# A change to a kernel

A Trainium2 kernel in raw Bass. Each change is traced through the code before it is run; then its result is given, and at the end why.

## The inputs

From the reference program:

~~~python
kernel_name = 'mk_macaron_d1_jaxref_r4_a1d12e'
_drawn_inputs = setup_inputs
def setup_inputs(seed: int=0):
    np.random.seed(seed)
    _w = jnp.asarray
    def _L0_attn_setup():
        import jax, jax.numpy as jnp
        import numpy as np
        D_MODEL = 512
        key = jax.random.key(seed)
        kx, kw, kb = jax.random.split(key, 3)
        B, T, D = (4, 1024, D_MODEL)
        x = jax.random.normal(kx, (B, T, D), dtype=jnp.float32)
        scale = 1.0 / np.sqrt(D)
        W = jax.random.uniform(kw, (D, 3 * D), dtype=jnp.float32, minval=-scale, maxval=scale)
        b = jax.random.uniform(kb, (3 * D,), dtype=jnp.float32, minval=-scale, maxval=scale)
        return {'x': x, 'W': W, 'b': b}
    _L0_attn_in = _L0_attn_setup()
    def _L0_ffn_setup():
        import jax, jax.numpy as jnp
        import numpy as np
        EPS = 1e-06
        Q_B = 128.0
        def layer_norm(x):
            mean = jnp.mean(x, axis=-1, keepdims=True)
            var = jnp.var(x, axis=-1, keepdims=True)
            return (x - mean) / jnp.sqrt(var + EPS)
        def absmax_quant(x):
            gamma = jnp.max(jnp.abs(x), axis=-1, keepdims=True)
            x_hat = jnp.clip(x * Q_B / gamma, -Q_B + EPS, Q_B - EPS)
            return x_hat * gamma / Q_B
        def ternarize_weights(w):
            gamma = jnp.mean(jnp.abs(w))
            return jnp.sign(jnp.round(w / (gamma + EPS))) * gamma
        def bitlinear(x, w):
            xn = layer_norm(x)
            x_hat = xn + jax.lax.stop_gradient(absmax_quant(xn) - xn)
            w_hat = w + jax.lax.stop_gradient(ternarize_weights(w) - w)
            return jnp.einsum('bsd,od->bso', x_hat, w_hat)
        key = jax.random.key(seed)
        k1, k2, k3 = jax.random.split(key, 3)
        B, S, D = (4, 512, 512)
        x = jax.random.normal(k1, (B, S, D), dtype=jnp.float32)
        w_fc = jax.random.normal(k2, (4 * D, D), dtype=jnp.float32) / np.sqrt(D)
        w_proj = jax.random.normal(k3, (D, 4 * D), dtype=jnp.float32) / np.sqrt(4 * D)
        return {'x': x, 'w_fc': w_fc, 'w_proj': w_proj}
    _L0_ffn_in = _L0_ffn_setup()
    _d = {'L0_attn_x': _L0_attn_in['x'], 'L0_attn_W': _L0_attn_in['W'], 'L0_attn_b': _L0_attn_in['b'], 'L0_ffn_w_fc': _L0_ffn_in['w_fc'], 'L0_ffn_w_proj': _L0_ffn_in['w_proj']}
    _x0 = _d['L0_attn_x']
    _d['L0_attn_x'] = jax.random.normal(jax.random.fold_in(jax.random.key(seed), 1), (2, 2048, 512), dtype=_x0.dtype)
    del _x0
    return _d
def setup_inputs(seed=0):
    import zlib
    import numpy as np
    out = dict(_drawn_inputs(seed))
    spreads = {}
    factors = {'L0_attn_b': 8.0}
    for name, (base, spread) in spreads.items():
        noise = np.random.default_rng([zlib.crc32(name.encode()), seed]).standard_normal(out[name].shape)
        drawn = base * np.exp(spread * noise) if base else spread * noise
        out[name] = jnp.asarray(drawn.astype(out[name].dtype))
    for name, factor in factors.items():
        out[name] = (out[name] * factor).astype(out[name].dtype)
    return out
~~~

## The kernel

This version passes the check below. Parts that the changes do not touch are left out, as marked.

~~~python
from contextlib import ExitStack
import concourse.bass as bass
from concourse import mybir
F32 = mybir.dt.float32
F16 = mybir.dt.float16
F8 = mybir.dt.float8e4
ALU = mybir.AluOpType
ACT = mybir.ActivationFunctionType
AX = mybir.AxisListType
P = 128
EPS_LN = 1e-5
EPS_BIT = 1e-6
# ... lines 13 to 18 left out
def wait(eng, sem, value):
    if isinstance(value, int) and value <= 0:
        return
    eng.wait_ge(sem, value)
def macaron_kernel(nc, x, WT, W, b, wfT, wpT, out):
    NB, T, D = x.shape
    F = wfT.shape[1]
    DC = D // P
    FB = F // P
    SUB = 4
    TOK = SUB * P
    NT = NB * T // TOK
    TPB = T // TOK
    RING = 4
    LAG = 4
    STEPS = FB
    NS = NT * SUB
    x_v = x.rearrange("b (s p) d -> p (b s) d", p=P)
    out_v = out.rearrange("b (s p) d -> p (b s) d", p=P)
# ... lines 38 to 40 left out
    W_v = W.rearrange("(c p) n -> p c n", p=P)
    b_v = b.rearrange("(c p) -> p c", p=P)
    with ExitStack() as ctx:
        def sb(name, shape, dt=F32):
            return ctx.enter_context(nc.sbuf_tensor(name, shape, dt))
        def sem(name):
            return ctx.enter_context(nc.semaphore(name))
# ... lines 48 to 55 stand in the diff
        Gacc = sb("Gacc", [P, DC, D])
        acc1 = sb("acc1", [P, TOK])
        acc2 = sb("acc2", [P, TOK])
        Tsum = sb("Tsum", [P, D])
        SB = sb("SB", [P, 2, D])
        Srow, Brow = SB[:, 0, :], SB[:, 1, :]
        ones32 = sb("ones32", [P, P])
        ones16 = sb("ones16", [P, P], F16)
        id32 = sb("id32", [P, P])
        id16 = sb("id16", [P, P], F16)
        scratch = sb("scratch", [P, 10240])
# ... lines 67 to 75 stand in the diff
        ub = region(9216, 1024).rearrange("p (r t) -> p r t", r=2)
# ... lines 77 to 84 stand in the diff
        low16 = SB[:].rearrange("p j d -> p (j d)").bitcast(F16).rearrange("p (s d) -> p s d", d=D)
        wf_st = X[:, 4 * SUB:8 * SUB, :].rearrange("p (c s) d -> p c (s d)", c=DC)
        wp_st = [X[:, 2 * SUB:4 * SUB, :], region(2048, 4096).rearrange("p (c d) -> p c d", d=D)]
        WT_st = X[:, 4 * SUB:6 * SUB, :]
        ut = region(4096, 2048, F16).rearrange("p (r h d) -> p r h d", r=4, h=2)
        def small(name, *shape):
            return sb(name, [P, *shape])
# ... lines 92 to 113 left out
        diag = sb("diag", [P, 2, 4, P])
        def bank(name):
            return ctx.enter_context(nc.psum_tensor(name, [P, 512], F32))
        H = [bank("H0"), bank("H1")]
        A = [bank(f"A{s}") for s in range(SUB)]
        S = [bank("S0"), bank("S1")]
        QB = S + H
        s_x = [sem(f"x_loaded{t}") for t in range(NT)]
        s_wf = [sem(f"wf_loaded{c}") for c in range(DC)]
        s_wp = [sem(f"wp_loaded{c}") for c in range(4)]
        s_WT, s_b = sem("WT_loaded"), sem("b_loaded")
        s_wst = [sem("Wchunk_loaded0"), sem("Wchunk_loaded1")]
        out_stored = sem("out_stored")
        const_ready = sem("const_ready")
        abs_dve, abs_act = sem("abs_dve"), sem("abs_act")
        total_ready = sem("total_ready")
        scal = sem("scalars_chain")
        thr_f = sem("thr_f")
        low_ready = sem("mask_ready")
        tern_f, tern_p = sem("tern_f"), sem("tern_p")
        tsum_ready, tsum_saved = sem("tsum_ready"), sem("tsum_saved")
        u_chain, u_scale, u_hi, u_lo, u_ready = (
            sem(n) for n in ("u_chain", "u_scale", "u_hi", "u_lo", "u_transposed"))
        u_saved = [sem("u_saved0"), sem("u_saved1")]
        ln_stat, ln_aggr, ln_pre, ln_pow, ln_r, ln_v, ln_hi, ln_lo = (
# ... lines 139 to 145 stand in the diff
        acc_hi, acc_lo, k_ready = sem("acc_hi"), sem("acc_lo"), sem("k_ready")
        stat_ready, post_step, post_pre, post_pow, p_sub, x_pre, x_sub = (
# ... lines 148 to 155 stand in the diff
                             "s_pow", "s_diag", "s_row", "s_saved"))
        mw_prod, mw_ready = sem("mu_W_product"), sem("mu_W_sum")
        qt, red_saved = sem("quad_term"), sem("red_saved")
        thr_p, sc_chain, sc_one = sem("thr_p"), sem("sc_chain"), sem("sc_one")
        POST = 8
        QN = 1 + 3 * (DC - 1)
        RC = 15
        block = ctx.enter_context(nc.Block())
        @block.sync
        def _(sp):
# ... lines 166 to 171 stand in the diff
            for c in range(4):
                sp.dma_start(wp_st[c // 2][:, 4 * (c % 2):4 * (c % 2) + 4, :],
                             wp_v[:, 4 * c:4 * c + 4, :]).then_inc(s_wp[c], 16)
# ... lines 175 to 180 stand in the diff
            load_x(7)
# ... lines 182 to 204 stand in the diff
                sp.dma_start(out_v[:, r, :], X[:, r, :]).then_inc(out_stored, 16)
            sp.wait_ge(out_stored, 16 * (NT - 1 + SUB))
        @block.gpsimd
        def _(pool):
            nc.gpsimd.memset(half[:], -0.5).then_inc(const_ready, 1)
            nc.gpsimd.memset(ones32[:], 1.0).then_inc(const_ready, 1)
            nc.gpsimd.memset(ones16[:], 1.0).then_inc(const_ready, 1)
            nc.gpsimd.memset(id32[:], 0.0).then_inc(const_ready, 1)
            nc.gpsimd.memset(id16[:], 0.0).then_inc(const_ready, 1)
            pool.wait_ge(const_ready, 5)
            for m in (id32, id16):
                nc.gpsimd.affine_select(out=m[:], in_=m[:], compare_op=ALU.not_equal, fill=1.0, base=0,
                                        pattern=[[-1, P]], channel_multiplier=1).then_inc(const_ready, 1)
            def rsqrt(dst, src, pre, done, k, per=1):
                pool.wait_ge(pre, per * (k + 1))
                nc.gpsimd.tensor_tensor(dst[:], src[:], half[:], ALU.pow).then_inc(done, 1)
            def tile(n, gram, nxt, with_q=False):
                for b in range(STEPS):
                    if b:
                        pool.wait_ge(gelu_done, FB * n + b + 1)
                        if b > 1:
                            pool.wait_ge(acc_one, (FB - 1) * n + b - 1)
                        nc.gpsimd.tensor_tensor(acc1[:], acc1[:] if b > 1 else gf[:, 0, :], gf[:, b % RING, :],
                                                ALU.add).then_inc(acc_one, 1)
                    if gram and b == 1:
                        rsqrt(pwA, veA, ln_pre["A"], ln_pow["A"], n - 1)
                    if nxt and b == (9 if with_q else 8):
                        rsqrt(pw, ve, ln_pre["F"], ln_pow["F"], n + 1)
                rsqrt(pwP, veP, post_pre, post_pow, n)
            def quad(o):
                for g in range(1, DC):
                    for i in range(3):
                        pool.wait_ge(mw_prod, 3 * (DC * o + g) + i + 1)
                        if g > 1:
                            pool.wait_ge(mw_ready, 3 * ((DC - 1) * o + g - 2) + i + 1)
                        nc.gpsimd.tensor_tensor(mu_sum[i], mu_sum[i], mu_term[i], ALU.add).then_inc(mw_ready, 1)
            rsqrt(pw, ve, ln_pre["F"], ln_pow["F"], 0)
            tile(0, False, True)
            for n in range(1, TPB + 1):
# ... lines 244 to 246 left out
            for n in range(TPB + 1, NT - 1):
# ... lines 248 to 250 left out
            quad(1)
            rsqrt(ip, prod, red_chain, s_pow, 1, RC)
            for n in range(NT + 1, NT + 3):
                tile(n, False, True, True)
            for n in range(NT + 3, 2 * NT - 1):
                tile(n, False, True, True)
# ... lines 257 to 275 stand in the diff
                pe.wait_ge(lo_done, FB * n + b + 1)
                if b == 0:
                    wait(pe, x_sub, SUB * n)
                for s in range(SUB):
                    for h in range(2):
                        last = nc.tensor.matmul(A[s][:], G2[:, b % LAG, h, s * P:(s + 1) * P], wp[:, b, :],
                                                start=(b == 0 and h == 0), stop=(b == FB - 1 and h == 1))
                    if b == FB - 1:
                        last.then_inc(p_sub, 1)
                if b < FB - 1:
                    last.then_inc(proj_done, 1)
            def gram(n, m, with_q):
                if m == 0:
                    pe.wait_ge(ln_lo["A"], SUB * n)
                if m < 2 and with_q:
                    pe.wait_ge(q_mul, SUB * (n - (NT - 1)) + 3 + m)
                if m >= 2:
                    pe.wait_ge(gram_saved, DC * (n - 1) + m - 1)
                w = D - m * P
                g = S[m % 2]
                for s in range(SUB):
                    for i, (l, r) in enumerate(((0, 0), (0, 1), (1, 0))):
                        last = nc.tensor.matmul(g[:, 0:w], hlA[:, l, s, m * P:(m + 1) * P],
                                                hlA[:, r, s, m * P:D],
                                                start=(s == 0 and i == 0), stop=(s == SUB - 1 and i == 2))
                if m == DC - 1:
                    for c in range(DC):
                        for s in range(SUB):
                            for h in range(2):
                                last = nc.tensor.matmul(g[:, 256 + c:257 + c], hlA[:, h, s, c * P:(c + 1) * P],
# ... lines 306 to 333 stand in the diff
                    if with_q and b in (1, 2):
                        q_product(n, b - 1)
                for b in range(LAG, STEPS):
                    if hooks:
                        hooks(b)
                    fc(n, b)
# ... lines 340 to 350 stand in the diff
                            pe.wait_ge(u_saved[1], 2 * n)
                        gram(n, b - 10, with_q)
                for i in range(SUB):
# ... lines 354 to 377 stand in the diff
                            last = nc.tensor.matmul(S[0][:, SUB * j + s:SUB * j + s + 1],
                                                    accp[:, j, h, s * P:(s + 1) * P], ones16[:, 0:1],
                                                    start=(h == 0), stop=(h == 1))
# ... lines 381 to 387 stand in the diff
                    k = 0
                    for i in range(DC - 1):
                        for j in range(i + 1, DC):
                            last = nc.tensor.transpose(ps[:, k * P:(k + 1) * P], GH[:, h, i, j * P:(j + 1) * P],
                                                       id16[:])
                            k += 1
                    last.then_inc(gt_ready, 1)
                for g in range(DC):
# ... lines 396 to 398 left out
                    for j, r in ((1, 0), (0, 1)):
                        r += 2 if g % 2 == 0 else 0
                        if g >= 2:
                            pe.wait_ge(gu_saved, 2 * (DC * o + g - 2) + r % 2 + 1)
                        for c in reversed(range(DC)) if g else range(DC):
                            first_c = DC - 1 if g else 0
                            last_c = DC - 1 - first_c
                            for i, (l, h) in enumerate(((0, 0), (0, 1), (1, 0))):
                                last = nc.tensor.matmul(QB[r][:], GH[:, l, c, m * P:(m + 1) * P], U[:, j, h, c, :],
                                                        start=(c == first_c and i == 0),
                                                        stop=(c == last_c and i == 2))
                        last.then_inc(gu_ready, 1)
                for r in (3, 4, 5, 0, 1, 2):
                    if r == 3:
                        pe.wait_ge(gu_saved, 2 * (DC * o + 2) + 2)
                        pe.wait_ge(mw_ready, 3 * (DC - 1) * (o + 1))
                    if r == 0:
                        pe.wait_ge(qd, QN * (o + 1))
                    a = sums[:, r, :] if r < 4 else more[:, r - 4, :]
                    for c in range(DC):
                        last = nc.tensor.matmul(H[0][:, DC * r + c:DC * r + c + 1], a[:, c * P:(c + 1) * P],
                                                ones32[:, 0:1], start=True, stop=True)
# ... lines 421 to 427 stand in the diff
                    for c in range(DC):
                        last = nc.tensor.matmul(S[j][:, c * P:(c + 1) * P], ones32[:], diag[:, j, c, :],
                                                start=True, stop=True)
# ... lines 431 to 438 stand in the diff
                             ).then_inc(total_ready, 1)
            def first(b):
                if b < 2 or b % 4 == 0:
                    pe.wait_ge(tern_f, b // 4 + 2 if b else 1)
                if b == 3:
                    pe.wait_ge(abs_act, 5)
                    pe.wait_ge(abs_dve, 4)
                    nc.tensor.matmul(A[0][:, 0:4], ones32[:], absum[:, 1, 0:4], start=True, stop=True
# ... lines 447 to 449 left out
                if b == 13:
                    pe.wait_ge(tern_p, 4)
                    for c in range(FB):
                        last = nc.tensor.matmul(S[1][:], ones16[:], wp[:, c, :], start=(c == 0),
                                                stop=(c == FB - 1))
                    last.then_inc(tsum_ready, 1)
# ... lines 456 to 462 stand in the diff
                        pe.wait_ge(u_lo, i + 1)
                        wait(pe, u_saved[i % 2], i // 2)
                        ps = S[i % 2][:].bitcast(F16).rearrange("p (h c t) -> p h c t", h=2, c=DC)
                        for h in range(2):
                            for c in range(DC):
                                last = nc.tensor.transpose(ps[:, h, c, :], ut[:, i % 4, h, c * P:(c + 1) * P],
                                                           id16[:])
                        last.then_inc(u_ready, 1)
# ... lines 471 to 473 left out
            for n in range(3, TPB + 1):
                tile(n, True, False, True)
            quad(0, TPB)
            for n in range(TPB + 1, NT - 1):
# ... lines 478 to 486 left out
                tile(n, False, True, True)
            tile(2 * NT - 1, False, False, False)
        @block.scalar
        def _(act):
            def ln_wait(kind, k, pair, before=None):
# ... lines 492 to 497 stand in the diff
                        act.wait_ge(ln_r["A"], 2 * (k + 1))
                    if before:
                        act.wait_ge(*before)
            def ln_rows(kind, k, t, dst, pair):
                buf = ub if kind == "Q" else vb
                for s in (2 * pair, 2 * pair + 1):
                    if kind == "F":
                        nb, r = nbF[:, s:s + 1], rf[:, s:s + 1]
                    else:
                        nb, r = nbA[:, bass.ds(SUB * t + s, 1)], rA[:, bass.ds(SUB * t + s, 1)]
                    nc.scalar.activation(buf[:, s % 2, :], X[:, SUB * t + s, :], ACT.Identity, bias=nb, scale=r
                                         ).then_inc(ln_v[kind], 1)
# ... lines 510 to 525 stand in the diff
                wait(act, acc_done, B - RING + 1)
                wait(act, acc_one, (FB - 1) * n + (max(b - RING, 1) if b >= RING else b - RING + 1))
                nc.scalar.activation(gf[:, b % RING, :], H[b % 2][:], ACT.Gelu, scale=hscale[:, 0:1]
                                     ).then_inc(gelu_done, 1)
            def split(n, b, rows):
                B = FB * n + b
                act.wait_ge(gelu_done, B + 1)
                if b >= LAG:
                    act.wait_ge(proj_done, (FB - 1) * n + b - LAG + 1)
                else:
                    wait(act, p_sub, SUB * n)
                nc.scalar.activation(G2[:, b % LAG, 0, :], gf[:, b % RING, :], ACT.Copy, scale=kap[:, 0:1]
                                     ).then_inc(hi_done, 1)
                wait(act, acc_done, B - RING + 1)
                if rows:
                    kind, k, _, _, pair, before = rows
                    ln_wait(kind, k, pair, before)
                nc.scalar.activation(sq[:, b % RING, :], gf[:, b % RING, :], ACT.Square).then_inc(sq_done, 1)
            def tile(n, with_gram, with_q, nxt, hooks=None, next_q=True):
# ... lines 545 to 553 stand in the diff
                    if with_q and next_q and b in (10, 12):
                        rows = ["Q", m + 1, m + 1, hlQ, (b - 10) // 2, (q_saved, SUB * (m + 1))]
                    if with_gram and b in (4, 6):
                        rows = ["A", n - 1, n - 1, hlA, (b - 4) // 2, (ln_lo["F"], SUB * (n + 1))]
                    if nxt and b in (11, 13):
                        rows = ["F", n + 1, t, hl, (b - 11) // 2,
                                (ln_lo["A"], SUB * n) if with_gram else (ln_lo["F"], SUB * (n + 1))]
                    if b:
                        split(n, b - 1, rows)
                    if rows:
# ... lines 564 to 585 stand in the diff
                nc.scalar.activation(view, src, ACT.Abs, accum_out=dst).then_inc(abs_act, 1)
                sums_done[0] += 1
            def abs_sum_p(c):
                act.wait_ge(s_wp[c], 16)
                abs_sum(wp_st[c // 2][:, 4 * (c % 2):4 * (c % 2) + 4, :], absum[:, 1, c:c + 1],
                        dump.rearrange("p (c d) -> p c d", d=D))
            act.wait_ge(s_x[0], 16)
            ln_wait("F", 0, 0)
            ln_rows("F", 0, 0, hl, 0)
            act.wait_ge(s_wf[1], 16)
            abs_sum(wf_st[:, 1, :], absum[:, 0, 1:2])
            ln_wait("F", 0, 1)
# ... lines 598 to 605 stand in the diff
            def first(b):
                if b == 1:
                    abs_sum_p(2)
                if b == 10:
                    act.wait_ge(s_x[1], 16)
            def scaled(n, b):
                if b in (3, 5):
# ... lines 613 to 615 left out
                    for i in (k, k + 1):
                        wait(act, u_ready, i - 3)
                        nc.scalar.activation(ut[:, i % 4, 0, :], WT_st[:, i, :], ACT.Copy, scale=raS[:, i:i + 1]
                                             ).then_inc(u_hi, 1)
                if b in (5, 8):
                    i = 4 * (n - 1) + 2 * (5, 8).index(b)
                    act.wait_ge(u_ready, i + 1)
                    nc.scalar.activation(U[:, i // 4, :, :, (i % 4) * P:(i % 4 + 1) * P],
                                         S[0][:].bitcast(F16).rearrange("p (h c t) -> p h c t", h=2, c=DC),
                                         ACT.Copy).then_inc(u_saved[0], 1)
# ... lines 626 to 632 left out
            for n in range(3, TPB + 1):
                tile(n, True, False, True)
            def quad(o):
                act.wait_ge(gram_saved, DC * TPB * (o + 1))
                act.wait_ge(acc_lo, 2 * (TPB * (o + 1) + 1))
                act.wait_ge(stat_ready, TPB * (o + 1) + 1)
                for m in range(DC):
                    nc.scalar.activation(GH[:, 0, m, m * P:D], Gacc[:, m, m * P:D], ACT.Copy).then_inc(g_hi, 1)
                act.wait_ge(gt_ready, 2 * o + 1)
                k = 0
                for i in range(DC - 1):
                    w = DC - 1 - i
                    last = nc.scalar.activation(
                        GH[:, 0, i + 1:DC, i * P:(i + 1) * P],
                        S[0][:].bitcast(F16)[:, k * P:(k + w) * P].rearrange("p (c d) -> p c d", c=w), ACT.Copy)
                    k += w
                last.then_inc(gt_saved, 1)
                for g in range(DC):
                    m = DC - 1 - g
                    if g == 0:
                        act.wait_ge(mu_saved, TPB * (o + 1))
                        act.wait_ge(ln_lo["F"], SUB * (TPB * (o + 1) + 2))
                    act.wait_ge(s_wst[g % 2], 16 * (2 * o + g // 2 + 1))
                    for i, j in enumerate((1, 2, 0)):
                        if g > 1:
                            act.wait_ge(mw_ready, 3 * ((DC - 1) * o + g - 2) + i + 1)
                        nc.scalar.activation((mu_sum if g == 0 else mu_term)[i], Wst[g % 2][:, j, :], ACT.Copy,
                                             scale=mu[:, m:m + 1]).then_inc(mw_prod, 1)
            quad(0)
            for n in range(TPB + 1, NT - 1):
                tile(n, True, False, True)
            for j in range(2):
                ln_wait("Q", 0, j)
                ln_rows("Q", 0, 0, hlQ, j)
# ... lines 667 to 676 left out
        def _(dve):
            V = nc.vector
            def ln_stats(kind, k, s, row):
                V.bn_stats((st if kind == "F" else stA)[:, s, :], X[:, row, :]).then_inc(ln_stat[kind], 1)
            def ln_var(kind, k, t):
                stats = st if kind == "F" else stA
                A0 = 5 * k
                dve.wait_ge(ln_stat[kind], SUB * (k + 1))
                V.tensor_tensor(msum[:], stats[:, :, 1], stats[:, :, 4], ALU.add).then_inc(ln_aggr[kind], 1)
                V.tensor_tensor(mdif[:], stats[:, :, 1], stats[:, :, 4], ALU.subtract).then_inc(ln_aggr[kind], 1)
                V.tensor_tensor(vsum[:], stats[:, :, 2], stats[:, :, 5], ALU.add).then_inc(ln_aggr[kind], 1)
                dve.wait_ge(ln_aggr[kind], A0 + 2)
                V.scalar_tensor_tensor(vdif[:], mdif[:], D / 4.0, mdif[:], ALU.mult, ALU.mult
                                       ).then_inc(ln_aggr[kind], 1)
                mean = mF[:] if kind == "F" else mA[:]
                V.tensor_scalar(mean, msum[:], 0.5, None, ALU.mult).then_inc(ln_mean[kind], 1)
                dve.wait_ge(ln_aggr[kind], A0 + 4)
                V.tensor_tensor(vtot[:], vsum[:], vdif[:], ALU.add).then_inc(ln_aggr[kind], 1)
                dve.wait_ge(ln_aggr[kind], A0 + 5)
                if kind == "A":
                    V.tensor_scalar(veA[:], vtot[:], 1.0 / D, EPS_LN, ALU.mult, ALU.add).then_inc(ln_pre["A"], 1)
# ... lines 698 to 701 left out
            def ln_scale(kind, k, t):
                if kind == "A":
                    dve.wait_ge(ln_pow["A"], k + 1)
                    V.tensor_scalar(rA[:, bass.ts(t, SUB)], pwA[:], XS, None, ALU.mult).then_inc(ln_r["A"], 1)
                    dve.wait_ge(ln_r["A"], 2 * k + 1)
                    dve.wait_ge(ln_mean["A"], k + 1)
                    V.scalar_tensor_tensor(nbA[:, bass.ts(t, SUB)], mA[:], -1.0, rA[:, bass.ts(t, SUB)],
                                           ALU.mult, ALU.mult).then_inc(ln_r["A"], 1)
                else:
                    dve.wait_ge(ln_r["F"], 4 * k + 1)
                    V.tensor_tensor(zz[:], rz[:], vtot[:], ALU.mult).then_inc(ln_r["F"], 1)
                    dve.wait_ge(ln_r["F"], 4 * k + 2)
                    dve.wait_ge(ln_pow["F"], k + 1)
                    V.scalar_tensor_tensor(rf[:], pw[:], XS, zz[:], ALU.mult, ALU.mult).then_inc(ln_r["F"], 1)
                    dve.wait_ge(ln_r["F"], 4 * k + 3)
                    dve.wait_ge(ln_mean["F"], k + 1)
                    V.scalar_tensor_tensor(nbF[:], mF[:], -1.0, rf[:], ALU.mult, ALU.mult).then_inc(ln_r["F"], 1)
            def ln_low(kind, k, s, dst):
                buf = ub if kind == "Q" else vb
                dve.wait_ge(ln_hi[kind], SUB * k + s + 1)
                dve.wait_ge(ln_v[kind], SUB * k + s + 1)
                V.tensor_tensor(dst[:, 1, s, :], buf[:, s % 2, :], dst[:, 0, s, :], ALU.subtract
                                ).then_inc(ln_lo[kind], 1)
            def ln_lows(kind, k, pair, dst):
                ln_low(kind, k, 2 * pair, dst)
                ln_low(kind, k, 2 * pair + 1, dst)
            def hidden(n, b):
                B = FB * n + b
# ... lines 730 to 738 left out
            def post_scalars(n):
# ... lines 740 to 745 left out
                V.tensor_scalar(negmk[:], S[0][:, 0:SUB], -1.0 / (AS1 * F), None, ALU.mult).then_inc(post_step, 1)
                dve.wait_ge(post_step, P0 + 1)
                V.tensor_tensor(m2[:], negmk[:], negmk[:], ALU.mult).then_inc(post_step, 1)
                dve.wait_ge(post_step, P0 + 2)
                V.scalar_tensor_tensor(var[:], S[0][:, SUB:2 * SUB], 1.0 / (AS2 * F), m2[:], ALU.mult, ALU.subtract
                                       ).then_inc(post_step, 1)
                dve.wait_ge(post_step, P0 + 3)
                V.tensor_scalar(varc[:], var[:], 0.0, None, ALU.max).then_inc(post_step, 1)
                dve.wait_ge(post_step, P0 + 4)
                V.tensor_scalar(veP[:], varc[:], ksq[:, 0:1], EPS_BIT, ALU.mult, ALU.add).then_inc(post_pre, 1)
                V.reciprocal(rzP[:], varc[:]).then_inc(post_step, 1)
                dve.wait_ge(post_step, P0 + 5)
                V.tensor_tensor(zP[:], rzP[:], varc[:], ALU.mult).then_inc(post_step, 1)
            def post_rows(n, t):
                dve.wait_ge(post_step, POST * n + 6)
                dve.wait_ge(post_pow, n + 1)
                V.scalar_tensor_tensor(cP[:], pwP[:], cs[:, 0:1], zP[:], ALU.mult, ALU.mult
                                       ).then_inc(post_step, 1)
                dve.wait_ge(post_step, POST * n + 7)
                V.tensor_tensor(nmc[:], negmk[:], cP[:], ALU.mult).then_inc(post_step, 1)
                dve.wait_ge(post_step, POST * (n + 1))
# ... lines 767 to 771 left out
            def post_product(n, t, pair):
                for s in (2 * pair, 2 * pair + 1):
# ... lines 774 to 776 left out
                    V.scalar_tensor_tensor(X[:, row, :], A[s][:], cP[:, s:s + 1], X[:, row, :],
                                           ALU.mult, ALU.add).then_inc(x_sub, 1)
            def gram_add(n, m):
                dve.wait_ge(gram_ready, DC * (n - 1) + m + 1)
# ... lines 781 to 784 left out
                V.scalar_tensor_tensor(Gacc[:, m, m * P:D], S[m % 2][:, 0:w], GS / XS / XS, Gacc[:, m, m * P:D],
                                       ALU.mult, ALU.add).then_inc(gram_saved, 1)
            def q_add_rows(n, s):
# ... lines 788 to 790 left out
                dve.wait_ge(q_ready, k + 1)
                if s >= 2:
                    dve.wait_ge(q_saved, k - 1)
                V.tensor_tensor(ub[:, s % 2, :], S[s % 2][:], Srow, ALU.mult).then_inc(q_mul, 1)
                V.tensor_tensor(X[:, row, :], X[:, row, :], Brow, ALU.add).then_inc(q_add, 1)
                dve.wait_ge(q_mul, k + 1)
                dve.wait_ge(q_add, k + 1)
                V.tensor_tensor(X[:, row, :], X[:, row, :], ub[:, s % 2, :], ALU.add).then_inc(q_saved, 1)
            def tile(n, with_gram, with_q, nxt, hooks=None, next_q=True, post=True):
# ... lines 800 to 804 left out
                for b in range(STEPS):
                    if with_gram and b < 2:
                        dve.wait_ge(x_sub, SUB * (n - 1) + 2 * (b + 1))
                    if with_q and b in (5, 9):
                        dve.wait_ge(q_saved, SUB * m + (2 if b == 5 else 4))
# ... lines 810 to 843 left out
            def ternary(j, src, dst, low, done):
                if pieces:
                    dve.wait_ge(*pieces[-1])
                V.tensor_scalar(low, src, theta[:, j, 1:2], None, ALU.is_lt).then_inc(low_ready, 1)
                dve.wait_ge(low_ready, len(pieces) + 1)
                V.scalar_tensor_tensor(dst, src, theta[:, j, 0:1], low, ALU.is_gt, ALU.subtract, saturate=False
                                       ).then_inc(done, 1)
# ... lines 851 to 873 left out
            V.tensor_reduce(gam[:, 0:1], A[1][:, 0:5], AX.X, ALU.add).then_inc(scal, 1)
# ... lines 875 to 893 left out
            def first(b):
# ... lines 895 to 898 left out
                if b == 1:
                    dve.wait_ge(total_ready, 2)
                    V.tensor_reduce(gam[:, 1:2], A[0][:, 0:4], AX.X, ALU.add).then_inc(scal, 1)
# ... lines 902 to 916 left out
                if b == 13:
                    dve.wait_ge(tsum_ready, 1)
                    V.tensor_copy(Tsum[:], S[1][:]).then_inc(tsum_saved, 1)
# ... lines 920 to 924 left out
            def scaled(n, b):
# ... lines 926 to 936 left out
                if b in (3, 5):
                    k = 4 * (n - 1) + b - 3
                    for i in (k, k + 1):
                        dve.wait_ge(u_hi, i + 1)
                        V.scalar_tensor_tensor(ut[:, i % 4, 1, :], WT_st[:, i, :], raS[:, i:i + 1],
                                               ut[:, i % 4, 0, :], ALU.mult, ALU.subtract).then_inc(u_lo, 1)
# ... lines 943 to 952 left out
            dve.wait_ge(tsum_saved, 1)
# ... lines 954 to 959 left out
            def quad(o, n):
                dve.wait_ge(gram_saved, DC * TPB * (o + 1))
# ... lines 962 to 967 left out
                for i in range(DC - 1):
                    w = DC - 1 - i
                    last = V.tensor_copy(GH[:, 1, i + 1:DC, i * P:(i + 1) * P],
                                         S[1][:].bitcast(F16)[:, k * P:(k + w) * P].rearrange("p (c d) -> p c d", c=w))
                    k += w
                last.then_inc(gt_saved, 1)
                post_rows(n, n % NT)
                post_product(n, n % NT, 1)
                for g in range(DC):
                    m = DC - 1 - g
                    r = 2 if g % 2 == 0 else 0
                    dve.wait_ge(s_wst[g % 2], 16 * (2 * o + g // 2 + 1))
                    wq_, wk_, wv_ = (Wst[g % 2][:, j, :] for j in range(3))
                    dve.wait_ge(gu_ready, 2 * (DC * o + g) + 1)
                    if g == 0:
                        V.tensor_tensor(sums[:, 0, :], QB[r][:], wk_, ALU.mult).then_inc(qd, 1)
# ... lines 984 to 1004 left out
            def quad_scale(o):
# ... lines 1006 to 1043 left out
                for j, col in ((0, scol), (1, bsc)):
                    for c in range(DC):
                        last = V.tensor_scalar(diag[:, j, c, :], id32[:], col[:, c:c + 1], None, ALU.mult)
# ... lines 1047 to 1090 left out
~~~

## The check

Each version is built for the chip and then run in the instruction-level simulator with its race detector on. The run must end, and the outputs must be finite and agree with the reference within bounds. A version can fail by a data race, a semaphore race, a deadlock, NaN or inf, wrong values, a read of memory that it has not written, or a refusal by the build. The simulator fills memory that was never written with NaN and refuses most reads of bytes that still belong to an earlier tile.

## Change 1, to the kernel above

~~~diff
--- before.py
+++ after.py
@@ -48,8 +48,9 @@
         X = sb("X", [P, NS, D])
         wf = sb("wf", [P, DC, F], F8)
         wp = sb("wp", [P, FB, D], F8)
-        xT = sb("xT", [P, 2, DC, TOK], F16)
-        qT = sb("qT", [P, 2, 2, DC, P], F16)
+        xT = sb("xT", [P, 2, 2 * DC, TOK], F16)
+        qT = sb("qT", [P, 2 * DC, TOK], F16)
+        muT = sb("muT", [P, 1024])
         G2 = sb("G2", [P, LAG, 2, TOK], F16)
         U = sb("U", [P, 2, 2, DC, D], F16)
         sq = sb("sq", [P, RING, TOK])
@@ -67,9 +68,11 @@
         def region(a, n, dt=F32):
             r = scratch[:, a:a + n]
             return r.bitcast(dt) if dt != F32 else r
-        hl = region(0, 2048, F16).rearrange("p (h s d) -> p h s d", h=2, s=SUB)
+        hl = region(0, 2048, F16).rearrange("p (s h d) -> p h s d", h=2, s=SUB)
+        hl_rows = region(0, 2048, F16).rearrange("p (s k) -> p s k", s=SUB)
         hlA = region(2048, 2048, F16).rearrange("p (h s d) -> p h s d", h=2, s=SUB)
-        hlQ = region(4096, 2048, F16).rearrange("p (h s d) -> p h s d", h=2, s=SUB)
+        hlQ = region(4096, 2048, F16).rearrange("p (s h d) -> p h s d", h=2, s=SUB)
+        hlQ_rows = region(4096, 2048, F16).rearrange("p (s k) -> p s k", s=SUB)
         gf = region(6144, 2048).rearrange("p (r t) -> p r t", r=4)
         accp = region(6144, 1024, F16).rearrange("p (a h t) -> p a h t", a=2, h=2)
         vb = region(8192, 1024).rearrange("p (r t) -> p r t", r=2)
@@ -77,8 +80,7 @@
         sums = G2[:].rearrange("p a h t -> p (a h t)").bitcast(F32).rearrange("p (r t) -> p r t", r=4)
         more = region(8192, 1024).rearrange("p (r t) -> p r t", r=2)
         mu_sum = [sums[:, 3, :], more[:, 0, :], more[:, 1, :]]
-        qT32 = qT[:].rearrange("p a h c t -> p (a h c t)").bitcast(F32)
-        mu_term = [qT32[:, 0:512], qT32[:, 512:1024], region(9728, 512)]
+        mu_term = [muT[:, 0:512], muT[:, 512:1024], region(9728, 512)]
         Wst = [region(a, 1536).rearrange("p (j d) -> p j d", j=3) for a in (2048, 0)]
         GH = region(6144, 2048, F16).rearrange("p (h c d) -> p h c d", h=2, c=DC)
         term = [region(a, 512) for a in (3584, 1536, 9216)]
@@ -139,7 +141,11 @@
             {k: sem(f"{n}{k}") for k in "FAQ"} for n in
             ("ln_stat", "ln_aggr", "ln_pre", "ln_pow", "ln_r", "ln_v", "ln_hi", "ln_lo"))
         ln_mean = {k: sem(f"ln_mean{k}") for k in "FA"}
-        t_ready, t_saved = sem("t_ready"), sem("t_saved")
+        xT_landed = [sem(f"xT_landed{i}") for i in range(SUB)]
+        qT_landed = [sem(f"qT_landed{i}") for i in range(SUB)]
+        def wait_turned(eng, landed, k):
+            for i in range(SUB):
+                wait(eng, landed[i], 16 * k)
         h_ready, gelu_done, sq_done, hi_done, lo_done, acc_done, acc_one, proj_done = (
             sem(n) for n in ("h_ready", "gelu_done", "sq_done", "hi_done", "lo_done", "acc_done",
                              "acc_one", "proj_done"))
@@ -148,8 +154,8 @@
             sem(n) for n in ("stat_ready", "post_step", "post_pre", "post_pow", "p_sub", "x_pre", "x_sub"))
         gram_ready, gram_saved = sem("gram_ready"), sem("gram_saved")
         mu_saved = sem("mu_saved")
-        qt_ready, qt_saved, q_ready, q_mul, q_add, q_saved = (
-            sem(n) for n in ("qt_ready", "qt_saved", "q_ready", "q_mul", "q_add", "q_saved"))
+        q_ready, q_mul, q_add, q_saved = (
+            sem(n) for n in ("q_ready", "q_mul", "q_add", "q_saved"))
         g_hi, g_lo, g_zero, gt_ready, gt_saved = (sem(n) for n in ("g_hi", "g_lo", "g_zero", "gt_ready", "gt_saved"))
         gu_ready, gu_saved, qd, red_ready, red_chain, s_pow, s_diag, s_row, s_saved = (
             sem(n) for n in ("gu_ready", "gu_saved", "quad_chain", "red_ready", "red_chain",
@@ -166,6 +172,32 @@
             def load_x(t):
                 sp.dma_start(X[:, t * SUB:(t + 1) * SUB, :],
                              x_v[:, t * SUB:(t + 1) * SUB, :]).then_inc(s_x[t], 16)
+            def turn_x(k, pair):
+                for i in (2 * pair, 2 * pair + 1):
+                    sp.wait_ge(ln_lo["F"], SUB * k + i + 1)
+                    wait(sp, h_ready, FB * (k - 1))
+                    sp.dma_start(xT[:, k % 2, :, i * P:(i + 1) * P], hl_rows[:, i, :], transpose=True
+                                 ).then_inc(xT_landed[i], 16)
+            def turn_q(m, pair):
+                for i in (2 * pair, 2 * pair + 1):
+                    sp.wait_ge(ln_lo["Q"], SUB * m + i + 1)
+                    wait(sp, q_ready, SUB * m)
+                    sp.dma_start(qT[:, :, i * P:(i + 1) * P], hlQ_rows[:, i, :], transpose=True
+                                 ).then_inc(qT_landed[i], 16)
+            def load_W(o):
+                for c in range(DC):
+                    if c == 0:
+                        sp.wait_ge(gram_ready, DC * TPB * (o + 1))
+                    if c == 1:
+                        wait_turned(sp, xT_landed, TPB * (o + 1) + 2)
+                    if c >= 2:
+                        sp.wait_ge(gu_saved, 2 * (DC * o + c - 1))
+                        sp.wait_ge(mw_prod, 3 * (DC * o + c - 1))
+                    sp.dma_start(Wst[c % 2], W_v[:, DC - 1 - c, :].rearrange("p (j d) -> p j d", j=3)
+                                 ).then_inc(s_wst[c % 2], 16)
+            def store(m):
+                sp.wait_ge(x_sub, SUB * (m + NT + 1))
+                sp.dma_start(out_v[:, bass.ts(m, SUB), :], X[:, bass.ts(m, SUB), :]).then_inc(out_stored, 16)
             load_x(0)
             for c in range(DC):
                 sp.dma_start(wf_st[:, c, :], wf_v[:, c, :]).then_inc(s_wf[c], 16)
@@ -175,6 +207,8 @@
             with nc.allow_non_contiguous_dma(reason="the bias, one element per partition"):
                 sp.dma_start(bcol[:], b_v).then_inc(s_b, 16)
             load_x(1)
+            turn_x(0, 0)
+            turn_x(0, 1)
             sp.wait_ge(tern_f, 5)
             sp.dma_start(WT_st, WT_v[:, 0:8, :]).then_inc(s_WT, 16)
             load_x(6)
@@ -182,23 +216,25 @@
             sp.wait_ge(tern_p, 4)
             load_x(2)
             load_x(3)
-            sp.wait_ge(u_lo, 8)
-            load_x(4)
-            load_x(5)
-            for o in range(NB):
-                for c in range(DC):
-                    if c == 0:
-                        sp.wait_ge(gram_ready, DC * TPB * (o + 1))
-                    if c == 1:
-                        sp.wait_ge(t_ready, SUB * (TPB * (o + 1) + 2))
-                    if c >= 2:
-                        sp.wait_ge(gu_saved, 2 * (DC * o + c - 1))
-                        sp.wait_ge(mw_prod, 3 * (DC * o + c - 1))
-                    sp.dma_start(Wst[c % 2], W_v[:, DC - 1 - c, :].rearrange("p (j d) -> p j d", j=3)
-                                 ).then_inc(s_wst[c % 2], 16)
-            for m in range(0, NT - 1):
-                sp.wait_ge(x_sub, SUB * (m + NT + 1))
-                sp.dma_start(out_v[:, bass.ts(m, SUB), :], X[:, bass.ts(m, SUB), :]).then_inc(out_stored, 16)
+            for n in range(2 * NT - 1):
+                if n == 2:
+                    sp.wait_ge(u_lo, 8)
+                    load_x(4)
+                    load_x(5)
+                if n == TPB + 1:
+                    load_W(0)
+                if n == NT - 1:
+                    turn_q(0, 0)
+                    turn_q(0, 1)
+                if n == NT + 1:
+                    load_W(1)
+                if n > NT:
+                    store(n - NT - 1)
+                for pair in range(2):
+                    if NT - 1 <= n < 2 * NT - 2:
+                        turn_q(n - (NT - 2), pair)
+                    turn_x(n + 1, pair)
+            store(NT - 2)
             for s in range(SUB):
                 r = (NT - 1) * SUB + s
                 sp.wait_ge(x_sub, SUB * (2 * NT - 1) + s + 1)
@@ -257,19 +293,12 @@
             tile(2 * NT - 1, False, False)
         @block.tensor
         def _(pe):
-            def transposes(i, k, src, sm_lo, dst_bank, done, chunk=0):
-                ps = dst_bank[:].bitcast(F16).rearrange("p (h c t) -> p h c t", h=2, c=DC)
-                pe.wait_ge(sm_lo, SUB * k + i + 1)
-                for h in range(2):
-                    for c in range(DC):
-                        last = nc.tensor.transpose(ps[:, h, c, :], src[:, h, i, c * P:(c + 1) * P], id16[:])
-                last.then_inc(done, 1)
             def fc(n, b):
                 B = FB * n + b
                 wait(pe, gelu_done, B - 1)
                 for c in range(DC):
                     for h in range(2):
-                        last = nc.tensor.matmul(H[b % 2][:], wf[:, c, b * P:(b + 1) * P], xT[:, h, c, :],
+                        last = nc.tensor.matmul(H[b % 2][:], wf[:, c, b * P:(b + 1) * P], xT[:, n % 2, DC * h + c, :],
                                                 start=(c == 0 and h == 0), stop=(c == DC - 1 and h == 1))
                 last.then_inc(h_ready, 1)
             def proj(n, b):
@@ -306,28 +335,24 @@
                                                         ones16[:, 0:1], start=(s == 0 and h == 0),
                                                         stop=(s == SUB - 1 and h == 1))
                 last.then_inc(gram_ready, 1)
-            def q_transpose(n, s):
+            def q_product(n, s):
                 m = n - (NT - 1)
+                pe.wait_ge(qT_landed[s], 16 * (m + 1))
+                if s == 0:
+                    pe.wait_ge(post_step, POST * (n - 1) + 3)
+                if s == 1:
+                    pe.wait_ge(gram_saved, DC * min(n - 1, NT))
+                    wait(pe, q_mul, SUB * m)
                 if s >= 2:
                     pe.wait_ge(q_mul, SUB * m + s - 1)
-                transposes(s, m, hlQ, ln_lo["Q"], S[s % 2], qt_ready)
-            def q_product(n, s):
-                m = n - (NT - 1)
-                pe.wait_ge(qt_saved, SUB * m + s + 1)
                 for c in range(DC):
                     for i, (l, r) in enumerate(((0, 0), (0, 1), (1, 0))):
-                        last = nc.tensor.matmul(S[s % 2][:], qT[:, s % 2, l, c, :], U[:, 0, r, c, :],
+                        last = nc.tensor.matmul(S[s % 2][:], qT[:, DC * l + c, s * P:(s + 1) * P], U[:, 0, r, c, :],
                                                 start=(c == 0 and i == 0), stop=(c == DC - 1 and i == 2))
                 last.then_inc(q_ready, 1)
             def tile(n, with_gram, with_q, nxt, hooks=None):
-                if with_q:
-                    pe.wait_ge(post_step, POST * (n - 1) + 3)
-                    q_transpose(n, 0)
-                    pe.wait_ge(t_saved, SUB * n + 2)
-                    q_transpose(n, 1)
+                wait_turned(pe, xT_landed, n + 1)
                 for b in range(LAG):
-                    if b == 0:
-                        pe.wait_ge(t_saved, SUB * (n + 1))
                     if hooks:
                         hooks(b)
                     fc(n, b)
@@ -340,11 +365,8 @@
                     if hooks and (b - LAG) % 4 == 0:
                         pe.wait_ge(tern_p, (b - LAG) // 4 + 1)
                     proj(n, b - LAG)
-                    if with_q:
-                        if b in (5, 6):
-                            q_transpose(n, b - 3)
-                        if b in (7, 8):
-                            q_product(n, b - 5)
+                    if with_q and b in (7, 8):
+                        q_product(n, b - 5)
                     if with_gram and 10 <= b < 14:
                         if hooks and b == 10:
                             pe.wait_ge(u_saved[0], 2 * n)
@@ -354,24 +376,14 @@
                     if hooks and i == 0:
                         pe.wait_ge(tern_p, 4)
                     if i == 3:
-                        stats(n, nxt)
+                        if with_gram:
+                            pe.wait_ge(gram_saved, DC * n)
+                        if with_q:
+                            pe.wait_ge(q_mul, SUB * (n - (NT - 2)))
+                        stats(n)
                     proj(n, FB - LAG + i)
-                    if nxt and i < 2:
-                        if i == 0:
-                            if with_gram:
-                                pe.wait_ge(gram_saved, DC * n)
-                            if with_q:
-                                pe.wait_ge(q_mul, SUB * (n - (NT - 2)))
-                            if hooks:
-                                pe.wait_ge(tsum_saved, 1)
-                        else:
-                            pe.wait_ge(gelu_done, FB * (n + 1))
-                        for j in (2 * i, 2 * i + 1):
-                            transposes(j, n + 1, hl, ln_lo["F"], QB[j], t_ready)
-            def stats(n, nxt):
+            def stats(n):
                 pe.wait_ge(acc_lo, 2 * (n + 1))
-                if nxt:
-                    pe.wait_ge(t_saved, SUB * (n + 1) + 1)
                 for j in range(2):
                     for s in range(SUB):
                         for h in range(2):
@@ -381,7 +393,7 @@
                 last.then_inc(stat_ready, 1)
             def quad(o, n):
                 pe.wait_ge(g_lo, DC * (o + 1))
-                pe.wait_ge(t_saved, SUB * (n + 2))
+                pe.wait_ge(gelu_done, FB * (n + 1))
                 pe.wait_ge(post_step, POST * n + 3)
                 for h in range(2):
                     ps = S[h][:].bitcast(F16)
@@ -421,7 +433,8 @@
                 last.then_inc(red_ready, 1)
                 pe.wait_ge(red_saved, o + 1)
             def rows(o, n):
-                pe.wait_ge(t_saved, SUB * (n + 2))
+                pe.wait_ge(gram_saved, DC * min(n, NT))
+                wait(pe, q_mul, SUB * (n - (NT - 2)))
                 pe.wait_ge(post_step, POST * n + 3)
                 for j in range(2):
                     pe.wait_ge(s_diag, 2 * o + j + 1)
@@ -431,8 +444,6 @@
                     last.then_inc(s_row, 1)
                 pe.wait_ge(s_saved, 2 * (o + 1))
             pe.wait_ge(const_ready, 7)
-            for i in range(SUB):
-                transposes(i, 0, hl, ln_lo["F"], QB[i], t_ready)
             pe.wait_ge(abs_dve, 3)
             pe.wait_ge(abs_act, 2)
             nc.tensor.matmul(A[1][:, 0:5], ones32[:], absum[:, 0, :], start=True, stop=True
@@ -456,7 +467,7 @@
             def scaled(n, b):
                 if b in (6, 9):
                     if b == 6:
-                        pe.wait_ge(t_saved, SUB * (n + 1))
+                        pe.wait_ge(tsum_saved, 1)
                         pe.wait_ge(post_step, POST * (n - 1) + 3)
                     k = 4 * (n - 1) + 2 * (6, 9).index(b)
                     for i in (k, k + 1):
@@ -492,6 +503,8 @@
                 if pair:
                     act.wait_ge(ln_lo[kind], SUB * k + 2)
                 else:
+                    if kind != "A":
+                        wait_turned(act, xT_landed if kind == "F" else qT_landed, k)
                     if kind == "F":
                         act.wait_ge(ln_r["F"], 4 * (k + 1))
                     elif kind == "A":
@@ -510,16 +523,6 @@
                 for s in (2 * pair, 2 * pair + 1):
                     act.wait_ge(ln_v[kind], SUB * k + s + 1)
                     nc.scalar.activation(dst[:, 0, s, :], buf[:, s % 2, :], ACT.Copy).then_inc(ln_hi[kind], 1)
-            def save_transposed(i, k, dst, ready, done):
-                act.wait_ge(ready, SUB * k + i + 1)
-                nc.scalar.activation(dst, QB[i][:].bitcast(F16).rearrange("p (h c t) -> p h c t", h=2, c=DC),
-                                     ACT.Copy).then_inc(done, 1)
-            def save_q(m, s):
-                act.wait_ge(qt_ready, SUB * m + s + 1)
-                if s >= 2:
-                    act.wait_ge(q_ready, SUB * m + s - 1)
-                nc.scalar.activation(qT[:, s % 2], S[s % 2][:].bitcast(F16).rearrange(
-                    "p (h c t) -> p h c t", h=2, c=DC), ACT.Copy).then_inc(qt_saved, 1)
             def gelu(n, b):
                 B = FB * n + b
                 act.wait_ge(h_ready, B + 1)
@@ -545,9 +548,6 @@
                 m = n - (NT - 1)
                 t = n + 1 - NT if with_q else n + 1
                 for b in range(STEPS + 1):
-                    if with_q and b == 0:
-                        save_q(m, 0)
-                        save_q(m, 1)
                     if b < STEPS:
                         gelu(n, b)
                     rows = []
@@ -564,22 +564,14 @@
                         ln_rows(*rows[:-1])
                     if hooks:
                         hooks(b)
-                    if with_q:
-                        if b in (6, 7):
-                            save_q(m, b - 4)
                 act.wait_ge(acc_done, FB * (n + 1) - RING + 1)
                 act.wait_ge(acc_one, (FB - 1) * (n + 1))
                 nc.scalar.activation(accp[:, 0, 0, :], acc1[:], ACT.Copy, scale=kacc1[:, 0:1]).then_inc(acc_hi, 1)
                 act.wait_ge(acc_done, FB * (n + 1))
                 nc.scalar.activation(accp[:, 1, 0, :], acc2[:], ACT.Copy, scale=kacc2[:, 0:1]).then_inc(acc_hi, 1)
-                if nxt:
-                    for i in range(SUB):
-                        if i == 0:
-                            act.wait_ge(h_ready, FB * (n + 1))
-                        save_transposed(i, n + 1, xT[:, :, :, i * P:(i + 1) * P], t_ready, t_saved)
             act.wait_ge(const_ready, 1)
             nc.scalar.activation(warm[:], half[:, 0:1], ACT.Gelu)
-            dump = qT[:].rearrange("p a h c t -> p (a h c t)")
+            dump = qT[:].rearrange("p k t -> p (k t)")[:, 0:F]
             sums_done = [0]
             def abs_sum(src, dst, view=dump):
                 wait(act, abs_act, sums_done[0])
@@ -598,8 +590,6 @@
             ln_rows("F", 0, 0, hl, 1)
             act.wait_ge(s_wf[3], 16)
             abs_sum(wf_st[:, 3, F // 2:F], absum[:, 0, 4:5], dump[:, 0:F // 2])
-            for i in range(SUB):
-                save_transposed(i, 0, xT[:, :, :, i * P:(i + 1) * P], t_ready, t_saved)
             abs_sum_p(0)
             abs_sum_p(1)
             act.wait_ge(scal, 5)
~~~

### Trace

1. Hunks in order.
   - Buffers: xT becomes [P,2,8,512] F16 (two slots), qT becomes [P,8,512], muT is new.
   - Views: hl and hlQ go row-major `(s h d)`, with hl_rows and hlQ_rows beside them. mu_term[0:2] moves to muT.
   - Semaphores: t_ready, t_saved, qt_ready and qt_saved go; xT_landed[4] and qT_landed[4] come, with `wait_turned`.
   - SP: `turn_x`, `turn_q`, `load_W`, `store`, and a new loop over n.
   - PE: `transposes` and `q_transpose` go; fc reads `xT[:, n % 2, DC * h + c, :]`; new waits in q_product, tile, quad, rows and scaled.
   - ACT: `save_transposed` and `save_q` go; ln_wait gains `wait_turned`; dump is the first 2048 elements of qT.

2. Constants: NT=8, TPB=4, FB=16, DC=4, SUB=4; tiles are n=0..15.

3. Space in bytes: X 65536, wf 8192, wp 8192, xT 16384, qT 8192, muT 4096, G2 8192, U 16384, sq 8192, Gacc 8192, acc1 and acc2 4096, Tsum 2048, SB 4096, constants 1536, scratch 40960, diag 4096. The sum is 208384. The Trainium skill gives about 208 KiB usable, so about 4,400 remain for the `small` tensors on left-out lines. The visible ones (rA and nbA at 32 floats, st and stA at 24, many of 1 to 4 floats) suggest roughly 2 to 3 KB. It probably fits; the exact total cannot be formed.

4. Is the DMA transpose legal and indexed properly? Source `hl_rows[:, i, :]` is [128,1024] F16, destination [128,8,128] in SBUF, issued from SP. The Trainium skill asks for HWDGE, a 2-byte dtype, an SBUF destination, partitions in multiples of 16 and 32-byte alignment; all hold. Source column h*512+c*128+p goes to partition p, block 4h+c, which is what fc and `qT[:, DC * l + c, ...]` read. Every transpose is on SP, so there is one stream and the two-stream corruption does not arise.

5. Can a transpose read hl before it is whole? `sp.wait_ge(ln_lo["F"], SUB * k + i + 1)` follows DVE's low write, which waited on ln_hi, so both halves are in. Can ACT overwrite hl too early? At k=1, pair 0, ACT waits for every xT_landed[i] ≥ 16; at k=15, ≥ 240. Pair 1 follows in ACT order, and DVE's low half waits on ln_hi. Ordered.

6. Can two DMAs share a landed semaphore in flight? turn_x(k+1) needs ln_lo of k+1, which needs ACT past 16(k+1) on all four. Increments on one semaphore never overlap. qT_landed has the same chain. This closes the partial-count hazard.

7. WAR on xT: turn_x(2) writes slot 0 after h_ready ≥ 16, the end of tile 0's fc; turn_x(15) waits for 224, tiles 0..13. Good. WAR on qT: turn_q(m) waits q_ready ≥ 4m, all products of m-1. The dump writes are ACT work far ahead of ln Q, whose chain feeds turn_q(0).

8. SP order and deadlock.
   - turn_x(0) precedes the tern_f wait and needs only ln F 0.
   - n=2 waits u_lo ≥ 8, reached in tile 2 at b=5; tile 2's xT was issued at n=1.
   - n=5: load_W(0) follows turn_x(5). Its gram_ready ≥ 16 comes from tiles 1..4, and gu_saved and mw_prod from quad(0), which needs no later turn.
   - n=9: load_W(1) needs gram_ready ≥ 32 and landed ≥ 160, which is k=9, issued at n=8.
   - store(0) at n=9 needs x_sub ≥ 36, supplied by tile 8's post_product in quad(1). Store(5) at n=14 needs 56, tile 13's post inside tile 14.
   - turn_q covers m=0 at n=7, then m=1..7 for n=7..13. ACT's Q/F/Q/F at b=10,11,12,13 matches SP's pair order.
   - Total out_stored is 7+4 = 11 DMAs, as waited.

   No cycle appears.

9. PSUM after removing t_saved. H: fc waits gelu_done B-1, covering the Gelu that read H[b%2] two blocks before. Quad writes QB[2], QB[3] = H only after `pe.wait_ge(gelu_done, FB * (n + 1))`. S[0] in stats: gram m=2 is covered by gram_saved 4n, q s=2 by q_mul 4(n-6). For hooked tiles, U transposes are closed by u_saved before gram.

10. q_product s=0 at n=7 waits post_step 8*6+3, the last stats read of S[0]. s=1 waits gram_saved 24 for S[1], and at n=8 also q_mul ≥ 4 for the previous s=3. s=2 and s=3 wait q_mul 4m+1 and 4m+2. rows covers gram, q and post_step alike. scaled at n=1, b=6 waits tsum_saved for S[1] and post_step 3 for S[0]. Each bank has its reader ahead of its writer.

11. The old t_ready wait in SP's load loop kept hl's reader ahead of scratch reuse by Wst[1]. Does anything overwrite hl while turn_x(5) still reads? Wst[1] is words 0..1535, and load_W c=1 waits landed ≥ 96. term[1] is words 1536..2047, hl row 3, written by DVE. For g ≥ 1 DVE has waited s_wst[1], whose DMA was issued after that landed wait, so it is ordered. At g=0 only s_wst[0] is waited, and the printed write goes straight to `sums[:, 0, :]`. QN = 1+3·3 fits terms from g=1 on, but the rest of g=0 stands on left-out lines, so no conflict is shown.

12. mu_term: why leave qT? At quad(1), qT already receives m=2, so reuse would collide; muT is private, written by ACT before Pool reads via mw_prod. mu_term[2] keeps its place in ub, behind ACT's ln_lo F wait: DVE does F's last lows after Q's.

13. Weighing: every new transpose has a producer wait, a landing wait and a WAR wait, and the removed PSUM waits have replacements. The riskiest access is reuse of hl by Wst[1] and term[1] beside the transpose read, closed by `wait_turned(sp, xT_landed, TPB * (o + 1) + 2)` and the s_wst[1] wait. Residual doubts are the space total and unseen g=0 lines. The forecast is a pass.

Verdict before the run: it passes the check (chance of passing: 75 in 100).

### Result

The version passed the check. It also gave the right result on a Trainium2 chip.

## Why change 1 passed

A near version failed with a semaphore race:

~~~text
SemaphoreRace: PE (I-4199) waits for semaphore $166 qT_landed >= 16, which can be met by SP (I-172) (incremented it to 16) and also by SP (I-174) (incremented it to 32): on hardware the wait may pass after either.
~~~

From that version to this one (the hunks that bear on the fault; 4 others are left out):

~~~diff
--- before.py
+++ after.py
@@ -142,5 +142,9 @@
             ("ln_stat", "ln_aggr", "ln_pre", "ln_pow", "ln_r", "ln_v", "ln_hi", "ln_lo"))
         ln_mean = {k: sem(f"ln_mean{k}") for k in "FA"}
-        xT_landed, qT_landed = sem("xT_landed"), sem("qT_landed")
+        xT_landed = [sem(f"xT_landed{i}") for i in range(SUB)]
+        qT_landed = [sem(f"qT_landed{i}") for i in range(SUB)]
+        def wait_turned(eng, landed, k):
+            for i in range(SUB):
+                wait(eng, landed[i], 16 * k)
         h_ready, gelu_done, sq_done, hi_done, lo_done, acc_done, acc_one, proj_done = (
             sem(n) for n in ("h_ready", "gelu_done", "sq_done", "hi_done", "lo_done", "acc_done",
@@ -180,5 +184,5 @@
                     wait(sp, q_ready, SUB * m)
                     sp.dma_start(qT[:, :, i * P:(i + 1) * P], hlQ_rows[:, i, :], transpose=True
-                                 ).then_inc(qT_landed, 16)
+                                 ).then_inc(qT_landed[i], 16)
             def load_W(o):
                 for c in range(DC):
@@ -334,5 +338,5 @@
             def q_product(n, s):
                 m = n - (NT - 1)
-                pe.wait_ge(qT_landed, 16 * (SUB * m + s + 1))
+                pe.wait_ge(qT_landed[s], 16 * (m + 1))
                 if s == 0:
                     pe.wait_ge(post_step, POST * (n - 1) + 3)
~~~

The easiest place to break is `q_product`: product s reads only `qT[:, DC * l + c, s * P:(s + 1) * P]` and starts before all four slices need have landed. `pe.wait_ge(qT_landed[s], 16 * (m + 1))` keeps it right, paired with `.then_inc(qT_landed[i], 16)`, so only slice s's transposes can raise that count.

The near version put all slices on one `qT_landed` and waited for `16 * (SUB * m + s + 1)`. For m=0, s=0 that is 16, the value in the message, which names PE (I-4199) and the two SP increments I-172 and I-174. These are likely the transposes of slices 0 and 1; the message does not name slices. Both may be in flight, and the Trainium skill's DMA page says completion is not FIFO per issuing engine and that two in-flight DMAs sharing a semaphore can fill each other's count. That page and the message give the same rule: a partial count does not say which transfer landed.

One slice's successive transposes cannot overlap either. `turn_q` for m+1 waits on `ln_lo["Q"]`, whose rows ACT begins only after `wait_turned(..., k)` with k=m+1. `xT` follows the same chain. WAR on `qT` is closed by `wait(sp, q_ready, SUB * m)`.

The trace in hindsight. The forecast was right. Step 6 decided it: per-slice semaphores plus ACT's wait on all four keep one semaphore's increments from overlapping, which closes the partial-count hazard the near version met. The space sum recounts to 208384 bytes, leaving about 4,400. Step 3's `small` total, step 11's first quad pass and step 12's order of DVE lows rested on left-out lines; step 4's element order assumed how the builder lays out the transpose. The result settles that the tensors fit, that the detector found no conflict there, and that the layout gives correct values in the simulator and on the chip.

To carry over. When engine copies become several DMA transposes in flight, check each wait for one slice: its count must be reachable only once that slice's transfer has landed, and where that count is a partial one, the next transfer on that semaphore must be held until the counted ones have landed.
